# A change to a kernel

A Trainium2 kernel in Tile for eight cores. Each change is traced through the code before it is run; then its result is given, and at the end why.

## The inputs

From the reference program:

~~~python
kernel_name = 'mk_adaln_d1_jaxref_r2_8eb56f'
_drawn_inputs = setup_float32
def setup_float32(seed: int=0):
    np.random.seed(seed)
    _w = jnp.asarray
    def _L0_attn_setup():
        import jax, jax.numpy as jnp
        import numpy as np
        DIM = 512
        EPS = 1e-12
        def _rmsnorm(x, gamma):
            norm = jnp.sqrt(jnp.sum(x * x, axis=-1, keepdims=True))
            scale = jnp.asarray(np.sqrt(x.shape[-1]), x.dtype)
            return x / jnp.maximum(norm, EPS) * scale * gamma
        key = jax.random.key(0)
        k1, k2, k3 = jax.random.split(key, 3)
        b, n, d = (2, 2048, DIM)
        x = jax.random.normal(k1, (b, n, d), dtype=jnp.float32)
        w_qkva = jax.random.normal(k2, (3 * d, d), dtype=jnp.float32) * (1.0 / np.sqrt(d))
        gamma = jnp.ones((d,), dtype=jnp.float32)
        return {'x': x, 'gamma': gamma, 'w_qkva': w_qkva}
    _L0_attn_in = _L0_attn_setup()
    def _L0_ffn_setup():
        import jax, jax.numpy as jnp
        import numpy as np
        K = 2
        CAP_FACTOR = 1.25
        key = jax.random.key(0)
        ks = jax.random.split(key, 6)
        B, T, C, H, E = (8, 1024, 512, 2048, 8)
        return {'x': jax.random.normal(ks[0], (B, T, C), dtype=jnp.float32), 'Wr': jax.random.normal(ks[1], (C, E), dtype=jnp.float32) * 0.02, 'W1': jax.random.normal(ks[2], (E, C, H), dtype=jnp.float32) * 0.02, 'b1': jax.random.normal(ks[3], (E, H), dtype=jnp.float32) * 0.02, 'W2': jax.random.normal(ks[4], (E, H, C), dtype=jnp.float32) * 0.02, 'b2': jax.random.normal(ks[5], (E, C), dtype=jnp.float32) * 0.02}
    _L0_ffn_in = _L0_ffn_setup()
    _L0_c = _w((lambda *s: np.random.randn(*s).astype(np.float32) * 0.05)(4, 512))
    _L0_wmod = _w((lambda *s: np.random.randn(*s).astype(np.float32) * 0.05)(512, 6 * 512) * 512 ** (-0.5))
    _d = {'L0_attn_x': _L0_attn_in['x'], 'L0_attn_gamma': _L0_attn_in['gamma'], 'L0_attn_w_qkva': _L0_attn_in['w_qkva'], 'L0_ffn_Wr': _L0_ffn_in['Wr'], 'L0_ffn_W1': _L0_ffn_in['W1'], 'L0_ffn_b1': _L0_ffn_in['b1'], 'L0_ffn_W2': _L0_ffn_in['W2'], 'L0_ffn_b2': _L0_ffn_in['b2'], 'L0_c': _L0_c, 'L0_wmod': _L0_wmod}
    _x0 = _d['L0_attn_x']
    _d['L0_attn_x'] = jax.random.normal(jax.random.fold_in(jax.random.key(0), 1), (4, 2048, 512), dtype=_x0.dtype)
    del _x0
    return _d
def setup_float32(seed=0):
    import zlib
    import numpy as np
    out = dict(_drawn_inputs(seed))
    spreads = {'L0_attn_gamma': (1.0, 0.2)}
    factors = {'L0_ffn_Wr': 4.154,
     'L0_ffn_W1': 4.39,
     'L0_ffn_b1': 8.0,
     'L0_ffn_W2': 3.63,
     'L0_ffn_b2': 26.619}
    for name, (base, spread) in spreads.items():
        noise = np.random.default_rng([zlib.crc32(name.encode()), seed]).standard_normal(out[name].shape)
        drawn = base * np.exp(spread * noise) if base else spread * noise
        out[name] = jnp.asarray(drawn.astype(out[name].dtype))
    for name, factor in factors.items():
        out[name] = (out[name] * factor).astype(out[name].dtype)
    return out
def setup_inputs():
    return {k: jnp.asarray(v).astype(jnp.bfloat16) for k, v in setup_float32(0).items()}
~~~

## The kernel

This version passes the check below.

~~~python
import numpy as np
import concourse.bass as bass
from concourse import mybir
from concourse.libnrt import PhysicalAddress, logical_to_physical_core_id
from concourse.replica_groups import get_dma_mask_from_physical
F32 = mybir.dt.float32
F16 = mybir.dt.float16
BF16 = mybir.dt.bfloat16
I32 = mybir.dt.int32
ACT = mybir.ActivationFunctionType
ALU = mybir.AluOpType
AX = mybir.AxisListType
NB, T, D, E, H, CAP = 4, 2048, 512, 8, 2048, 320
NC = 8
TL = T // NC
SP = 107
NS = 3 * SP
ALL = ("core_a", "core_b", "hbm")
def input_shard_spec():
    return {
        "L0_attn_x": (None, ALL, None),
        "L0_ffn_W1": (ALL, None, None),
        "L0_ffn_b1": (ALL, None),
        "L0_ffn_W2": (ALL, None, None),
        "L0_ffn_b2": (ALL, None),
    }
def _tables():
    p = np.arange(128)
    t = np.arange(TL)
    f16, f32 = np.float16, np.float32
    r = np.arange(8)
    h128 = np.zeros((128, 128 + 2 * TL), f16)
    h128[:, 0:128] = np.eye(128)
    for j in range(2):
        h128[:, 128 + j * TL : 128 + (j + 1) * TL] = 2 * p[:, None] + j <= t[None, :]
    f128 = np.zeros((128, 128 + 8 + 8 + 3), f32)
    f128[:, 0:128] = np.eye(128)
    f128[:, 128:136] = r * NS - 1.0
    f128[:, 136:144] = -1e-6 * r
    f128[:SP, 144:147] = np.arange(SP)[:, None] + SP * np.arange(3)[None, :]
    f8 = np.broadcast_to(np.arange(NS)[None, :], (8, NS)).astype(f32).copy()
    h8 = np.zeros((8, 17), f16)
    h8[:, 0:8] = r[:, None] < r[None, :]
    h8[:, 8:16] = r[:, None] <= r[None, :]
    h8[:, 16] = 256.0 * r
    core = np.zeros((8, 128, 104), f32)
    for c in range(8):
        m = np.zeros((8, 8), f32)
        m[:, 0:4] = ((r > 0) & (r < c))[:, None]
        m[:, 4:8] = (r < c)[:, None]
        n = np.zeros((4, 8), f32)
        n[:] = (r > 0) & (r >= c)
        core[c, :, 0:64] = m.reshape(64)
        core[c, :, 64:96] = n.reshape(32)
        core[c, :, 96:104] = r < c
    return dict(h128=h128, f128=f128, f8=f8, h8=h8, core=core)
def kernel(tc, ins, outs):
    nc = tc.nc
    V, S, G, PE = nc.vector, nc.scalar, nc.gpsimd, nc.tensor
    out = outs[0]
    x_in, gamma, wqkva = ins["L0_attn_x"], ins["L0_attn_gamma"], ins["L0_attn_w_qkva"]
    wr_in, w1_in, b1_in = ins["L0_ffn_Wr"], ins["L0_ffn_W1"], ins["L0_ffn_b1"]
    w2_in, b2_in, c_in, wmod_in = ins["L0_ffn_W2"], ins["L0_ffn_b2"], ins["L0_c"], ins["L0_wmod"]
    tb = {k: nc.inline_tensor(v, name="tbl_" + k) for k, v in _tables().items()}
    Xd = [nc.dram_tensor(f"xd{b}", [8, 128, 1024], F16) for b in range(NB)]
    Yd = [nc.dram_tensor(f"yd{b}", [8, 3, SP, D], BF16) for b in range(NB)]
    with (
        tc.sbuf_pool(name="const", bufs=1) as K,
        tc.sbuf_pool(name="work", bufs=2) as W,
        tc.psum_pool(name="psum", bufs=2) as P,
    ):
        ev = [K.tile([64, 128], F32, name=f"ev{b}") for b in range(NB)]
        incs = [K.tile([8, TL], F16, name=f"inc{b}") for b in range(NB)]
        tots = [K.tile([8, 8], F32, name=f"tots{b}") for b in range(NB)]
        Ob = [K.tile([128, 7, 1024], BF16, name=f"Ob{i}") for i in range(2)]
        shared = [z[:] for z in ev + incs + tots + Ob] + [z[:] for z in Xd + Yd]
        pid = nc.sync.partition_id()
        xt = [K.tile([128, 2, D], BF16, name=f"x{b}") for b in range(NB)]
        def load(name, shape, dt, src, eng=None, **kw):
            t_ = K.tile(shape, dt, name=name, **kw)
            (eng or nc.sync).dma_start(out=t_[:], in_=src)
            return t_
        def loadx(b):
            nc.sync.dma_start(out=xt[b][:], in_=x_in[b].rearrange("(p j) d -> p j d", j=2))
        wraw = K.tile([128, 12, D], BF16, name="wraw", tag="w2")
        wqv = wqkva.rearrange("(m p) d -> p m d", p=128)
        def loadw(g):
            nc.sync.dma_start(out=wraw[:, 4 * g : 4 * g + 4, :], in_=wqv[:, 4 * g : 4 * g + 4, :])
        crow = load("crow", [4, D], BF16, c_in[:, :], eng=nc.scalar)
        loadx(0)
        id16t = load("id16", [128, 128], F16, tb["h128"][:, 0:128])
        wmv = wmod_in.rearrange("(k p) n -> p k n", p=128)
        wma = K.tile([128, 4, 1024], BF16, name="wma", tag="h1")
        nc.sync.dma_start(out=wma[:], in_=wmv[:, :, 0:1024])
        loadw(2)
        gT0 = load("gT0", [128, 4], BF16, gamma.rearrange("(k p) -> p k", p=128))
        loadw(1)
        loadw(0)
        loadx(1)
        f128 = load("f128", [128, 147], F32, tb["f128"][:, :])
        wmb = K.tile([128, 4, 2048], BF16, name="wmb", tag="w1")
        nc.sync.dma_start(out=wmb[:], in_=wmv[:, :, 1024:3072])
        wr0 = load("wr0", [128, 4, 8], BF16, wr_in.rearrange("(k p) e -> p k e", p=128))
        coret = K.tile([128, 104], F32, name="coret")
        nc.sync.dma_start(out=coret[:], in_=tb["core"][bass.ds(pid, 1), :, :].rearrange("o p f -> (o p) f"))
        loadx(2)
        Ut = load("U", [128, 2 * TL], F16, tb["h128"][:, 128:])
        f8 = load("f8", [8, NS], F32, tb["f8"][:, :])
        h8 = load("h8", [8, 17], F16, tb["h8"][:, :])
        b1T0 = load("b1T0", [128, 16], BF16, b1_in[0].rearrange("(k p) -> p k", p=128))
        b2T0 = load("b2T0", [128, 4], BF16, b2_in[0].rearrange("(k p) -> p k", p=128))
        loadx(3)
        id16, U = id16t[:], Ut[:].rearrange("p (j t) -> p j t", j=2)
        ident, rowadd, tie, slotv = f128[:, 0:128], f128[:, 128:136], f128[:, 136:144], f128[0:SP, 144:147]
        cM = coret[:, 0:64].rearrange("p (r i) -> p r i", r=8)
        cN = coret[:, 64:96].rearrange("p (i r) -> p i r", i=4)
        cB = coret[:, 96:104]
        ones32 = K.tile([128, 128], F32, name="ones32")
        zeros = K.tile([128, TL], F32, name="zeros")
        mhalf = K.tile([128, 2], F32, name="mhalf")
        idb = K.tile([128, 128], BF16, name="idb")
        gT = K.tile([128, 4], F32, name="gT")
        G.memset(mhalf[:], -0.5)
        G.memset(ones32[:], 1.0)
        G.memset(zeros[:], 0.0)
        dz = K.tile([128, 512], BF16, name="dz", tag="dz")
        V.memset(dz[:], 0.0)
        scT = K.tile([128, 4, 4], F16, name="scT")
        scB = K.tile([128, 4, 4, 128], F16, name="scB")
        modT = K.tile([128, 24, 4], F32, name="modT")
        Abc = K.tile([128, NB, D], F16, name="Abc", tag="Abc")
        Sbc = K.tile([128, NB, D], F16, name="Sbc", tag="Sbc")
        wT = K.tile([128, 4, 3 * D], F16, name="wT")
        gaT = K.tile([128, 4, 4], F32, name="gaT")
        gbT = K.tile([128, 4, 4], F32, name="gbT")
        gbb = K.tile([128, 4, 4], F32, name="gbb")
        gbB = K.tile([128, 2, D], F16, name="gbB")
        ones16 = K.tile([128, 128], F16, name="ones16")
        b2T = K.tile([128, 4], F32, name="b2T")
        G.memset(ones16[:], 1.0)
        A2s = K.tile([128, 4, 4], F32, name="A2s")
        b1T = K.tile([128, 16], F32, name="b1T")
        wrf = K.tile([128, 4, NB, 8], F32, name="wrf")
        wx = K.tile([128, 4, NB, 2, 8], F16, name="wx")
        wsum = K.tile([128, NB, 8], F32, name="wsum")
        cst = K.tile([128, NB, 8], F32, name="cst")
        x1 = [K.tile([128, 2, D], F16, name=f"x1_{b}") for b in range(NB)]
        st = [dict() for _ in range(NB)]
        def warm(n):
            pz = P.tile([128, 512], F32, name="pz", tag="mm", bufs=4)
            for _ in range(n):
                PE.matmul(pz[:], dz[:, 0:128], dz[:], start=True, stop=True)
        def silu_c():
            sig = K.tile([4, D], F32, name="sigc")
            S.activation(sig[:], crow[:], ACT.Sigmoid)
            V.tensor_copy(idb[:], id16)
            sc = K.tile([4, D], F16, name="sc")
            V.tensor_tensor(sc[:], crow[:], sig[:], ALU.mult)
            pt = P.tile([128, 4, 4], F16, name="tpc", tag="sm")
            for k in range(4):
                PE.transpose(pt[:, k, :], sc[:, k * 128 : (k + 1) * 128], id16[0:4, 0:4])
            V.tensor_copy(scT[:], pt[:])
            V.tensor_copy(scB[:], scT[:].unsqueeze(3).to_broadcast([128, 4, 4, 128]))
            V.tensor_copy(gT[:], gT0[:])
        def modbc(b):
            for n in range(2):
                pm = P.tile([128, D], F32, name="pmb", tag="mm", bufs=4)
                for k in range(4):
                    PE.matmul(pm[:], scB[:, k, b, :], wma[:, k, n * D : (n + 1) * D], start=k == 0, stop=k == 3)
                if n == 0:
                    S.copy(Sbc[:, b, :], pm[:])
                else:
                    S.activation(Abc[:, b, :], pm[:], ACT.Identity, bias=ones32[:, 0:1])
        def gbbc(b):
            src = gbb if b else gbT
            dg = W.tile([128, 4, 128], F16, name="dgb", bufs=1)
            G.tensor_tensor(dg[:], id16.unsqueeze(1).to_broadcast([128, 4, 128]), src[:, :, NB - 1].unsqueeze(2).to_broadcast([128, 4, 128]), ALU.mult)
            yield
            pg = P.tile([128, D], F32, name="pg", tag="mm", bufs=4)
            PE.matmul(pg[:], ones16[:], dg[:].rearrange("p k c -> p (k c)"), start=True, stop=True)
            S.copy(gbB[:, b, :], pg[:])
            yield
        def w_transposes(g):
            for h in range(2):
                pw = P.tile([128, 2, 4, 128], BF16, name="pw", tag="mm", bufs=4)
                for i in range(2):
                    k = 2 * h + i
                    for m in range(4):
                        PE.transpose(pw[:, i, m, :], wraw[:, 4 * g + m, k * 128 : (k + 1) * 128], idb[:])
                for i in range(2):
                    k = 2 * h + i
                    dst, src = wT[:, k, g * D : (g + 1) * D], pw[:, i].rearrange("p m c -> p (m c)")
                    if i or g == 0:
                        S.activation(dst, src, ACT.Copy, scale=gT[:, k : k + 1])
                    else:
                        V.tensor_scalar(dst, src, gT[:, k : k + 1], None, ALU.mult)
        def mod2():
            pm = P.tile([128, 16, 4], F32, name="pm", tag="sm")
            for m in range(16):
                for k in range(4):
                    PE.matmul(pm[:, m, :], wmb[:, k, m * 128 : (m + 1) * 128], scT[:, k, :], start=k == 0, stop=k == 3)
            S.copy(modT[:, 8:24, :], pm[:])
            yield
            sgn = W.tile([128, 4, 4], F32, name="sgn")
            V.tensor_scalar(sgn[:], modT[:, 8:12, :], 0.0, 2.0, ALU.is_ge, ALU.mult)
            mag = W.tile([128, 4, 4], F32, name="mag")
            V.scalar_tensor_tensor(mag[:], modT[:, 8:12, :], -1.0, modT[:, 8:12, :], ALU.mult, ALU.max)
            V.tensor_scalar(mag[:], mag[:], 0.25, None, ALU.max)
            V.scalar_tensor_tensor(gaT[:], sgn[:], -1.0, mag[:], ALU.add, ALU.mult)
            V.tensor_scalar(A2s[:], modT[:, 16:20, :], 1.0, None, ALU.add)
            bc = [128, 4, NB, 8]
            wrb = wr0[:].unsqueeze(2).to_broadcast(bc)
            V.tensor_tensor(wrf[:], wrb, A2s[:].unsqueeze(3).to_broadcast(bc), ALU.mult)
            V.tensor_copy(wx[:, :, :, 0, :], wrf[:])
            V.tensor_tensor(wx[:, :, :, 1, :], wrf[:], wx[:, :, :, 0, :], ALU.subtract)
            wsb = K.tile(bc, F32, name="wsb")
            G.tensor_tensor(wsb[:], wrb, modT[:, 12:16, :].unsqueeze(3).to_broadcast(bc), ALU.mult)
            sgb = W.tile([128, 4, 4], F32, name="sgb")
            G.tensor_scalar(sgb[:], modT[:, 20:24, :], 0.0, 2.0, ALU.is_ge, ALU.mult)
            G.tensor_scalar(sgb[:], sgb[:], -1.0, None, ALU.add)
            mgb = W.tile([128, 4, 4], F32, name="mgb")
            G.tensor_tensor(mgb[:], sgb[:], modT[:, 20:24, :], ALU.mult)
            G.tensor_scalar(mgb[:], mgb[:], 0.25, None, ALU.max)
            G.tensor_tensor(gbT[:], sgb[:], mgb[:], ALU.mult)
            G.tensor_copy(b1T[:], b1T0[:])
            G.tensor_copy(b2T[:], b2T0[:])
            G.tensor_tensor(gbb[:], gbT[:], b2T[:].unsqueeze(2).to_broadcast([128, 4, 4]), ALU.mult)
            yield
            pc = P.tile([128, 2, NB, 8], F32, name="pc", tag="sm")
            for n, src in enumerate((wrf, wsb)):
                for k in range(4):
                    PE.matmul(pc[:, n], ones32[:], src[:, k], start=k == 0, stop=k == 3)
            S.copy(wsum[:], pc[:, 0])
            V.tensor_tensor(cst[:], pc[:, 1], tie.unsqueeze(1).to_broadcast([128, NB, 8]), ALU.add)
            yield
        def gate(later, earlier):
            dep = mybir.DependencyInfo(mybir.DependencyClass.Sync, mybir.DependencyReason.DATA)
            tc.add_manual_dep(later.ins, earlier.ins.name, dep, reason="gate")
        def s1(b):
            src = xt[b]
            bs = W.tile([128, 2, 6], F32, name="bs")
            mv = W.tile([128, 2, 2], F32, name="mv")
            for j in range(2):
                V.bn_stats(bs[:, j, :], src[:, j, :])
            for j in range(2):
                V.bn_aggr(mv[:, j, :], bs[:, j, :])
            ve = W.tile([128, 2], F32, name="ve")
            V.tensor_scalar(ve[:], mv[:, :, 1], 1e-5, None, ALU.add)
            rs = W.tile([128, 2], F32, name="rs")
            G.tensor_tensor(rs[:], ve[:], mhalf[:], ALU.pow)
            yield
            nm = W.tile([128, 2], F32, name="nm")
            V.scalar_tensor_tensor(nm[:], mv[:, :, 0], -1.0, rs[:], ALU.mult, ALU.mult)
            h = W.tile([128, 2, D], F16, name="h")
            for j in range(2):
                if b:
                    S.activation(h[:, j, :], src[:, j, :], ACT.Identity, bias=nm[:, j : j + 1], scale=rs[:, j : j + 1])
                else:
                    V.tensor_scalar(h[:, j, :], src[:, j, :], rs[:, j : j + 1], nm[:, j : j + 1], ALU.mult, ALU.add)
            yield
            sq = W.tile([128, D], BF16, name="sq", bufs=1)
            n2 = W.tile([128, 2], F32, name="n2")
            for j in range(2):
                V.tensor_tensor(h[:, j, :], h[:, j, :], Abc[:, b, :], ALU.mult)
                V.tensor_tensor(h[:, j, :], h[:, j, :], Sbc[:, b, :], ALU.add)
                S.activation(sq[:], h[:, j, :], ACT.Square, accum_out=n2[:, j : j + 1])
                yield
            nx = W.tile([128, 2], F32, name="nx")
            V.tensor_scalar(nx[:], n2[:], 1e-24, None, ALU.max)
            rn = W.tile([128, 2], F32, name="rn")
            G.tensor_tensor(rn[:], nx[:], mhalf[:], ALU.pow)
            yield
            tp = P.tile([128, 4, 2, 128], F16, name="tp1", tag="tp")
            for j in range(2):
                V.tensor_scalar(h[:, j, :], h[:, j, :], rn[:, j : j + 1], float(np.sqrt(512.0)), ALU.mult, ALU.mult)
                for k in range(4):
                    PE.transpose(tp[:, k, j, :], h[:, j, k * 128 : (k + 1) * 128], id16)
                if j == 0:
                    yield
            hn = W.tile([128, 4, TL], F16, name="hn")
            S.copy(hn[:].rearrange("q k (p j) -> q k j p", j=2), tp[:])
            st[b]["hn"] = hn
            yield
        def s1x(b):
            tp = P.tile([128, 4, 2, 128], BF16, name="tpx", tag="tp")
            for j in range(2):
                for k in range(4):
                    PE.transpose(tp[:, k, j, :], xt[b][:, j, k * 128 : (k + 1) * 128], idb[:])
            xT = W.tile([128, 4, 2, 128], BF16, name="xT")
            S.copy(xT[:], tp[:])
            st[b]["xT"] = xT
        def s2(b):
            hn = st[b]["hn"]
            a = W.tile([128, 4, TL], F32, name="a", bufs=1)
            loc = W.tile([128, 4, TL], F16, name="loc")
            pr = W.tile([128, 4, TL], F16, name="pr")
            q = W.tile([128, 4, TL], F16, name="q")
            def mm(dst, m):
                for k in range(4):
                    PE.matmul(dst, wT[:, k, m * 128 : (m + 1) * 128], hn[:, k, :], start=k == 0, stop=k == 3)
            for k in range(4):
                pm = P.tile([128, 2, TL], F32, name="pak", tag="mm", bufs=4)
                mm(pm[:, 0, :], 8 + k)
                mm(pm[:, 1, :], 4 + k)
                S.activation(a[:, k, :], pm[:, 0, :], ACT.Sigmoid)
                V.tensor_tensor_scan(loc[:, k, :], a[:, k, :], pm[:, 1, :], 0.0, ALU.mult, ALU.add)
                V.tensor_tensor_scan(pr[:, k, :], a[:, k, :], zeros[:], 1.0, ALU.mult, ALU.add)
                yield
            mk = W.tile([128, 8], F32, name="mk")
            V.tensor_copy(mk[:, 0:4], pr[:, :, TL - 1])
            V.tensor_copy(mk[:, 4:8], loc[:, :, TL - 1])
            pk = P.tile([8, 128], F32, name="pk", tag="sm")
            PE.transpose(pk[:], mk[:], ident)
            msg = W.tile([8, 128], F32, name="msg")
            V.tensor_copy(msg[:], pk[:])
            send(b, 0, ev[b][:], msg[:], repeat="R i c -> S (R i) c")
            yield
            for h in range(2):
                pm = P.tile([128, 2, TL], F32, name="pq", tag="mm", bufs=4)
                mm(pm[:, 0, :], 2 * h)
                mm(pm[:, 1, :], 2 * h + 1)
                for i in range(2):
                    k = 2 * h + i
                    S.activation(q[:, k, :], pm[:, i, :], ACT.Copy, scale=gaT[:, k, b : b + 1])
                yield
            ql = W.tile([128, 4, TL], F16, name="ql")
            qp = W.tile([128, 4, TL], F16, name="qp")
            V.tensor_tensor(ql[:], q[:], loc[:], ALU.mult)
            st[b].update(ql=ql, qp=qp)
            yield
            V.tensor_tensor(qp[:], q[:], pr[:], ALU.mult)
            yield
        def s3(b):
            ql, qp, xT = st[b]["ql"], st[b]["qp"], st[b]["xT"]
            qlj = ql[:].rearrange("c k (p j) -> c k j p", j=2)
            qpj = qp[:].rearrange("c k (p j) -> c k j p", j=2)
            pl = P.tile([128, 2, 16], F32, name="pl", tag="sm")
            px = []
            for j in range(2):
                p_ = P.tile([128, D], F32, name="px", tag="mm", bufs=4)
                px.append(p_)
                PE.matmul(p_[:], idb[:], xt[b][:, j, :], start=True, stop=False)
                for k in range(4):
                    PE.matmul(p_[:, k * 128 : (k + 1) * 128], qlj[:, k, j, :], id16, start=False, stop=False)
                yield
            recv(b, 0, ev[b][:])
            ct = P.tile([128, 8, 8], F32, name="ct", tag="sm")
            PE.transpose(ct[:].rearrange("p r i -> p (r i)"), ev[b][:], ident[0:64, 0:64])
            cm = W.tile([128, 8, 8], F32, name="cm")
            V.tensor_tensor(cm[:].rearrange("p i r -> p r i"), ct[:], cM, ALU.mult)
            V.tensor_tensor(cm[:, 0:4], cm[:, 0:4], cN, ALU.add)
            sc9 = W.tile([128, 4, 8], F32, name="sc9")
            V.tensor_tensor_scan(
                sc9[:].rearrange("p k r -> p (k r)"), cm[:, 0:4].rearrange("p k r -> p (k r)"), cm[:, 4:8].rearrange("p k r -> p (k r)"), 0.0, ALU.mult, ALU.add
            )
            gc = sc9[:, :, 7]
            dgc = W.tile([128, 4, 128], F16, name="dgc")
            for k in range(4):
                V.tensor_scalar(dgc[:, k, :], id16, sc9[:, k, 7:8], None, ALU.mult)
            wc = W.tile([128, 4, 8], F16, name="wc")
            V.tensor_tensor(wc[:], wrf[:, :, b, :], gc.unsqueeze(2).to_broadcast([128, 4, 8]), ALU.mult)
            yield
            for j in range(2):
                for k in range(4):
                    PE.matmul(px[j][:, k * 128 : (k + 1) * 128], qpj[:, k, j, :], dgc[:, k, :], start=False, stop=k == 3)
            yield
            for j in range(2):
                for k in range(4):
                    PE.matmul(pl[:, j, :], xT[:, k, j, :], wx[:, k, b].rearrange("p h e -> p (h e)"), start=k == 0, stop=False)
                for k in range(4):
                    PE.matmul(pl[:, j, :], qlj[:, k, j, :], wx[:, k, b].rearrange("p h e -> p (h e)"), start=False, stop=False)
                for k in range(4):
                    PE.matmul(pl[:, j, 0:8], qpj[:, k, j, :], wc[:, k, :], start=False, stop=k == 3)
            yield
            bs = W.tile([128, 2, 6], F32, name="bs")
            mv = W.tile([128, 2, 2], F32, name="mv")
            for j in range(2):
                V.bn_stats(bs[:, j, :], px[j][:])
            for j in range(2):
                V.bn_aggr(mv[:, j, :], bs[:, j, :])
            ve = W.tile([128, 2], F32, name="ve")
            V.tensor_scalar(ve[:], mv[:, :, 1], 1e-5, None, ALU.add)
            rs = W.tile([128, 2], F32, name="rs")
            G.tensor_tensor(rs[:], ve[:], mhalf[:], ALU.pow)
            nm = W.tile([128, 2], F32, name="nm")
            V.tensor_scalar(nm[:], mv[:, :, 0], -1.0, None, ALU.mult)
            lr = W.tile([128, 2, 8], F32, name="lr")
            V.tensor_copy(lr[:], pl[:, :, 8:16])
            V.tensor_tensor(lr[:], pl[:, :, 0:8], lr[:], ALU.add)
            for j in range(2):
                V.scalar_tensor_tensor(lr[:, j, :], wsum[:, b, :], nm[:, j : j + 1], lr[:, j, :], ALU.mult, ALU.add)
            yield
            nmr = W.tile([128, 2], F32, name="nmr")
            V.tensor_tensor(nmr[:], nm[:], rs[:], ALU.mult)
            xr = W.tile([128, 2, D], F16, name="xr")
            for j in range(2):
                S.activation(xr[:, j, :], px[j][:], ACT.Identity, bias=nmr[:, j : j + 1], scale=rs[:, j : j + 1])
            l = W.tile([128, 2, 8], F32, name="l")
            for j in range(2):
                V.scalar_tensor_tensor(l[:, j, :], lr[:, j, :], rs[:, j : j + 1], cst[:, b, :], ALU.mult, ALU.add)
            mx = W.tile([128, 2, 8], F32, name="mx")
            for j in range(2):
                V.max(mx[:, j, :], l[:, j, :])
            m1 = mx[:, :, 0:1].to_broadcast([128, 2, 8])
            m2 = mx[:, :, 1:2].to_broadcast([128, 2, 8])
            sel = K.tile([128, 2, 8], F16, name=f"sel{b}")
            V.tensor_tensor(sel[:], l[:], m2, ALU.is_ge)
            yield
            pi = P.tile([8, TL], F32, name="pi", tag="sm")
            for j in range(2):
                PE.matmul(pi[:], sel[:, j, :], U[:, j, :], start=j == 0, stop=j == 1)
            it = W.tile([8, TL], F16, name="it")
            V.tensor_copy(it[:], pi[:])
            tl = W.tile([8, 1], F32, name="tl")
            V.tensor_copy(tl[:], pi[:, TL - 1 : TL])
            send(b, 1, incs[b][:], it[:], rearrange="R S t -> S R t")
            yield
            send(b, 3, Xd[b][:], xr[:].rearrange("p j d -> p (j d)"), repeat="R p f -> S R p f")
            send(b, 2, tots[b][:], tl[:], repeat="R e c -> S e (R c)")
            yield
            for j in range(2):
                S.copy(x1[b][:, j, :], px[j][:])
                yield
            oh1 = K.tile([128, 2, 8], F32, name=f"oh1_{b}")
            V.tensor_tensor(oh1[:], l[:], m1, ALU.is_equal)
            d = W.tile([128, 2, 8], F32, name="d")
            V.tensor_tensor(d[:], l[:], m1, ALU.subtract)
            s_ = W.tile([128, 2, 8], F32, name="s_")
            S.activation(s_[:], d[:], ACT.Sigmoid)
            om = W.tile([128, 2, 8], F32, name="om")
            V.tensor_scalar(om[:], s_[:], -1.0, 1.0, ALU.mult, ALU.add)
            V.reciprocal(om[:], om[:])
            ex = W.tile([128, 2, 8], F32, name="ex")
            V.tensor_tensor(ex[:], s_[:], om[:], ALU.mult)
            z = W.tile([128, 2], F32, name="z")
            V.tensor_reduce(z[:], ex[:], AX.X, ALU.add)
            V.reciprocal(z[:], z[:])
            pe_ = K.tile([128, 2, 8], F32, name=f"prob{b}")
            V.tensor_tensor(pe_[:], ex[:], z[:].unsqueeze(2).to_broadcast([128, 2, 8]), ALU.mult)
            st[b].update(sel=sel, oh1=oh1, prob=pe_)
            yield
        def s4(b):
            inc = incs[b]
            recv(b, 1, inc[:])
            po = P.tile([8, 2], F32, name="po", tag="sm")
            for i in range(2):
                PE.matmul(po[:, i : i + 1], h8[:, 8 * i : 8 * i + 8], inc[:, TL - 1 : TL], start=True, stop=True)
            of = W.tile([8, 2], F32, name="of")
            V.tensor_copy(of[:], po[:])
            g1 = W.tile([8, NS], F32, name="g1", bufs=1)
            V.tensor_scalar(g1[:], f8[:], of[:, 1:2], None, ALU.is_ge)
            oh = W.tile([8, 3, SP], F16, name="ohr")
            V.scalar_tensor_tensor(oh[:].rearrange("p s q -> p (s q)"), f8[:], of[:, 0:1], g1[:], ALU.is_ge, ALU.subtract)
            rh = W.tile([8, 2], F16, name="rh")
            V.tensor_copy(rh[:, 0:1], of[:, 0:1])
            G.tensor_copy(rh[:, 1:2], h8[:, 16:17])
            yield
            pa = P.tile([SP, 3, 2], F32, name="pa", tag="sm")
            for s in range(3):
                PE.matmul(pa[:, s, :], oh[:, s, :], rh[:], start=True, stop=True)
            thr = W.tile([SP, 3], F32, name="thr")
            V.tensor_tensor(thr[:], slotv, pa[:, :, 0], ALU.subtract)
            bas = W.tile([SP, 3], F32, name="bas")
            V.tensor_copy(bas[:], pa[:, :, 1])
            cnt = W.tile([SP, 3], F32, name="cnt")
            jk = W.tile([SP, TL], BF16, name="jk", bufs=1)
            for s in range(3):
                pb = P.tile([SP, TL], F32, name="pb", tag="sm" if s == 2 else "tp")
                PE.matmul(pb[:], oh[:, s, :], inc[:], start=True, stop=True)
                V.tensor_scalar(jk[:], pb[:], thr[:, s : s + 1], 0.0, ALU.is_le, ALU.add, accum_out=cnt[:, s : s + 1])
            tk = W.tile([SP, 3], F32, name="tk")
            V.tensor_tensor(tk[:], cnt[:], bas[:], ALU.add)
            ix = W.tile([SP, 3], I32, name="ix")
            V.tensor_scalar(ix[:], tk[:], float(T - 1), None, ALU.min)
            yield
            recv(b, 3, Xd[b][:])
            xg = W.tile([SP, 3, D], F16, name="xg")
            rows = Xd[b][:].rearrange("r p (j d) -> (r p j) d", j=2)
            for s in range(3):
                G.indirect_dma_start(xg[:, s, :], None, rows, bass.IndirectOffsetOnAxis(ap=ix[:, s : s + 1], axis=0))
            st[b]["xg"] = xg
            yield
        def s4b(b):
            xg = st[b]["xg"]
            hT = W.tile([128, 4, NS], BF16, name="hT")
            for h in range(2):
                tp = P.tile([128, 2, 324], F16, name="tp3", tag="tp")
                for i in range(2):
                    k = 2 * h + i
                    for s in range(3):
                        PE.transpose(tp[:, i, s * 108 : s * 108 + SP], xg[:, s, k * 128 : (k + 1) * 128], id16[0:SP, 0:SP])
                for i in range(2):
                    k = 2 * h + i
                    dst = hT[:, k, :].rearrange("c (s q) -> c s q", s=3)
                    src = tp[:, i].rearrange("c (s q) -> c s q", s=3)[:, :, 0:SP]
                    sc_, bi = A2s[:, k, b : b + 1], modT[:, 12 + k, b : b + 1]
                    if i:
                        S.activation(dst, src, ACT.Identity, bias=bi, scale=sc_)
                    else:
                        st[b]["hTi"] = V.tensor_scalar(dst, src, sc_, bi, ALU.mult, ALU.add)
                st[b]["hT"] = hT
                yield
        def s5(b):
            hT = st[b]["hT"]
            h1 = K.tile([128, 16, NS], BF16, name="h1", tag="h1")
            for m in range(16):
                ph = P.tile([128, NS], F32, name="ph", tag="mm", bufs=4)
                for k in range(4):
                    PE.matmul(ph[:], w1[:, k, m * 128 : (m + 1) * 128], hT[:, k, :], start=k == 0, stop=k == 3)
                S.activation(h1[:, m, :], ph[:], ACT.Relu, bias=b1T[:, m : m + 1])
                yield
            if b == NB - 1:
                ys = W.tile([SP, 3, D], BF16, name="ys")
                for t in range(3):
                    py = P.tile([SP, D], F32, name="py", tag="mm", bufs=4)
                    for k in range(16):
                        PE.matmul(py[:], h1[:, k, t * SP : (t + 1) * SP], w2[:, k, :], start=k == 0, stop=k == 15)
                        if k % 2 and k < 15:
                            yield
                    V.tensor_tensor(ys[:, t, :], py[:], gbB[0:SP, 0, :], ALU.mult)
                    V.tensor_tensor(ys[:, t, :], ys[:, t, :], gbB[0:SP, 1, :], ALU.add)
                    post(b, t, ys)
                    yield
                return
            yT = W.tile([128, 4, NS], BF16, name="yT", bufs=1)
            st[b]["yT"] = yT
            for c in range(4):
                py = P.tile([128, NS], F32, name="py", tag="mm", bufs=4)
                for k in range(16):
                    PE.matmul(py[:], w2[:, k, c * 128 : (c + 1) * 128], h1[:, k, :], start=k == 0, stop=k == 15)
                    if k % 4 == 3 and k < 15:
                        yield
                S.activation(yT[:, c, :], py[:], ACT.Identity, bias=gbb[:, c, b : b + 1], scale=gbT[:, c, b : b + 1])
                yield
        def post(b, t, ys):
            send(b, 4, Yd[b][:, t], ys[:, t, :], repeat="R p f -> S R p f")
            if t == 0:
                gate(cc.last_trigger, st[b - 2]["od"] if b >= 2 else st[b]["ob0"])
        def s5b(b):
            yT = st[b]["yT"]
            ys = W.tile([SP, 3, D], BF16, name="ys")
            for t in range(3):
                tp = P.tile([SP, 4, 128], BF16, name="tp4", tag="tp")
                for c in range(4):
                    PE.transpose(tp[:, c, :], yT[:, c, t * SP : (t + 1) * SP], idb[:])
                (V.tensor_copy if t == 1 else S.copy)(ys[:, t, :], tp[:].rearrange("p c d -> p (c d)"))
                post(b, t, ys)
                yield
        def s6(b):
            recv(b, 2, tots[b][:])
            om_ = W.tile([8, 8], F32, name="offm")
            V.tensor_tensor(om_[:], tots[b][:], cB[0:8, :], ALU.mult)
            o1 = W.tile([8, 1], F32, name="o1")
            V.tensor_reduce(o1[:], om_[:], AX.X, ALU.add)
            dg8 = W.tile([8, 8], F32, name="dg8")
            V.tensor_scalar(dg8[:], ident[0:8, 0:8], o1[:], None, ALU.mult)
            yield
            pp = P.tile([128, 2, 8], F32, name="pp", tag="sm")
            sel, oh1, prob = st[b]["sel"], st[b]["oh1"], st[b]["prob"]
            for j in range(2):
                for i in range(2):
                    PE.matmul(pp[:, j, :], U[:, i, :].rearrange("q (p j) -> q j p", j=2)[:, j, :], sel[:, i, :], start=i == 0, stop=False)
                PE.matmul(pp[:, j, :], ones32[0:8, :], dg8[:], start=False, stop=True)
            yield
            ke = W.tile([128, 2, 8], F32, name="ke")
            V.tensor_scalar(ke[:], pp[:], float(CAP), None, ALU.is_le)
            ro = W.tile([128, 2, 8], F32, name="ro")
            V.tensor_tensor(ro[:], pp[:], rowadd.unsqueeze(1).to_broadcast([128, 2, 8]), ALU.add)
            mk = W.tile([128, 2, 2, 8], F32, name="mk2")
            V.tensor_tensor(mk[:, 0], oh1[:], ke[:], ALU.mult)
            V.tensor_tensor(mk[:, 1], sel[:], ke[:], ALU.mult)
            V.tensor_tensor(mk[:, 1], mk[:, 1], mk[:, 0], ALU.subtract)
            tmp = W.tile([128, 2, 2, 8], F32, name="tmp2")
            V.tensor_tensor(tmp[:], mk[:], ro[:].unsqueeze(1).to_broadcast([128, 2, 2, 8]), ALU.mult)
            fi = W.tile([128, 2, 2], F32, name="fi")
            V.tensor_reduce(fi[:], tmp[:], AX.X, ALU.add)
            ci = K.tile([128, 2, 2], I32, name=f"ci{b}")
            V.tensor_copy(ci[:], fi[:])
            tmp3 = W.tile([128, 2, 2, 8], F32, name="tmp3")
            V.tensor_tensor(tmp3[:], mk[:], prob[:].unsqueeze(1).to_broadcast([128, 2, 2, 8]), ALU.mult)
            wt = K.tile([128, 2, 2], F32, name=f"wt{b}")
            V.tensor_reduce(wt[:], tmp3[:], AX.X, ALU.add)
            st[b].update(ci=ci, wt=wt)
            yield
        def s7(b):
            ci, wt = st[b]["ci"], st[b]["wt"]
            recv(b, 4, Yd[b][:])
            yrows = Yd[b][:].rearrange("r s p d -> (r s p) d")
            ob = K.tile([128, 2, D], BF16, name="ob", tag="Sbc")
            yg = K.tile([128, 2, 2, D], BF16, name="yg", tag="Abc")
            for j in range(2):
                for i in range(2):
                    G.indirect_dma_start(yg[:, j, i, :], None, yrows, bass.IndirectOffsetOnAxis(ap=ci[:, i, j : j + 1], axis=0))
            yield
            ow = Ob[b % 2]
            last = b == NB - 1
            flat = ob[:].rearrange("p j d -> p (j d)")
            for j in range(2):
                V.scalar_tensor_tensor(x1[b][:, j, :], yg[:, j, 0, :], wt[:, 0, j : j + 1], x1[b][:, j, :], ALU.mult, ALU.add)
                V.scalar_tensor_tensor(ob[:, j, :], yg[:, j, 1, :], wt[:, 1, j : j + 1], x1[b][:, j, :], ALU.mult, ALU.add)
            if last:
                collect([(cc.sems[7 * b + 5 + j], ow[:, :, j * D : (j + 1) * D], ob[:, j, :]) for j in range(2)])
            else:
                collect([(cc.sems[7 * b + 5], ow[:], flat)])
            nc.sync.dma_start(out=out[b, 0:TL].rearrange("(p j) d -> p (j d)", j=2), in_=flat)
            yield
        def collect(parts):
            for arm in tc.SwitchCoreId([mybir.EngineType.Pool], n=128):
                r = arm.logical % 8
                n = sum(get_dma_mask_from_physical(peer(arm, q).phys, arm.pa.phys).bit_count() for q in range(1, 8))
                to = peer(arm, 0)
                for sem, dst, src in parts:
                    if r:
                        cc.remote_dma(dst[:, r - 1, :], src, remote_sem=sem, pid=to.pnc, routing_id=to.rid, dma_engine_mask=get_dma_mask_from_physical(arm.pa.phys, to.phys))
                    else:
                        cc.wait_inc(sem, n, acquire=[dst])
        def peer(arm, r):
            log = arm.logical - arm.logical % 8 + r
            return PhysicalAddress.from_phys(logical_to_physical_core_id(log, arm.node_id_4), node_id=arm.node_id_4)
        def s8(b):
            for arm in tc.SwitchCoreId([mybir.EngineType.SP], n=128):
                if arm.logical % 8 == 0:
                    if b < NB - 1:
                        st[b]["od"] = nc.sync.dma_start(out=out[b, TL:].rearrange("(r p j) d -> p r (j d)", r=7, j=2), in_=Ob[b % 2][:])
                    else:
                        for j in range(2):
                            nc.sync.dma_start(out=out[b, TL:].rearrange("(r p j) d -> p r j d", r=7, j=2)[:, :, j, :], in_=Ob[b % 2][:, :, j * D : (j + 1) * D])
            yield
        with (
            tc.collective(replica_groups=[list(range(8))], shared_outs=shared, sems=7 * NB) as cc,
            tc.manual_schedule(),
        ):
            incv = {}
            def send(b, i, dst, src, **kw):
                incv[b, i] = incv.get((b, i), 0) + cc.remote_dma_broadcast_einops(dst, src, remote_sem=cc.sems[7 * b + i], **kw)
            def recv(b, i, dst):
                cc.wait_inc(cc.sems[7 * b + i], incv[b, i], acquire=[dst])
            gens = {}
            fns = dict(s1=s1, s2=s2, s3=s3, s4=s4, s4b=s4b, s5=s5, s5b=s5b, s6=s6, s7=s7, s8=s8)
            def adv(name, n=1):
                if name.startswith("warm."):
                    warm(int(name[5:]))
                    return True
                if name not in gens:
                    f, b = name.split(".")
                    gens[name] = fns[f](int(b))
                for _ in range(n):
                    if next(gens[name], 1) == 1:
                        return False
                return True
            def full(name):
                while adv(name):
                    pass
            def seq(*items):
                for it in items:
                    if isinstance(it, tuple):
                        adv(*it)
                    elif callable(it):
                        it()
                    else:
                        full(it)
            m2 = mod2()
            fns["s1x"] = lambda b: iter([s1x(b)])
            fns["m2"] = lambda b: m2
            fns["mb"] = lambda b: iter([modbc(b)])
            def obz(i):
                st[i]["ob0"] = nc.sync.dma_start(out=Ob[i][:].rearrange("p r f -> p (r f)"), in_=w1_in[0].rearrange("(p r) h -> p (r h)", r=4)[:, 0:7168])
                gate(st[i]["ob0"], st[0]["hTi"])
            fns["obz"] = lambda b: iter([obz(b)])
            fns["gb"] = gbbc
            fns["wt"] = lambda b: iter([w_transposes(b)])
            fns["sc"] = lambda b: iter([silu_c()])
            ORDER = """
                warm.6 sc.0 s1.0 mb.0 warm.4 *3xs1.0 wt.2 s1.0 wt.1 *2xs1.0 *4xs2.0 wt.0 s1x.0 s2.0 *2xm2.0 *2xs2.0 m2.0 mb.1
                *2xs2.0 *2xs3.0 s1.1 s3.0 warm.6 *2xs3.0 W mb.2 s3.0 warm.10 *5xs3.0 s1.1 mb.3 *5xs1.1 s4.0 *2xs2.1 *2xs4.0
                *7xs2.1 s1x.1 *2xs3.1 s3.0 *2xs4b.0 gb.0 s3.1 s5.0 obz.0 obz.1 s5.0 s1.2 s5.0 *2xs3.1 s5.0 gb.0 gb.1 s5.0 s3.1
                *2xs5.0 s1.2 s5.0 gb.1 s5.0 s3.1 s5.0 *2xs1.2 *2xs5.0 *4xs3.1 s5.0 s1.2 *2xs5.0 *2xs1.2 s5.0 s4.1 *2xs5.0 s2.2
                *2xs5.0 *2xs4.1 s5.0 s2.2 s5.0 s2.2 s5.0 s2.2 s5.0 s1x.2 *3xs5.0 s2.2 s5.0 s3.1 s5.0 *2xs2.2 s5.0 *2xs4b.1 s5.0
                *2xs2.2 s5.0 *2xs3.2 *2xs5.1 *3xs5b.0 s5.1 s3.2 *2xs5.1 s1.3 s5.1 *2xs3.2 *2xs5.1 s3.2 *2xs5.1 s1.3 *2xs5.1
                s3.2 s5.1 *2xs1.3 *2xs5.1 *4xs3.2 s5.1 s1.3 *2xs5.1 *2xs1.3 s5.1 s4.2 *2xs5.1 s2.3 *2xs5.1 *2xs4.2 s5.1 s2.3
                s5.1 s2.3 s5.1 s2.3 s1x.3 s5.1 s6.0 *2xs5.1 s2.3 s6.0 s5.1 s3.2 *2xs2.3 s5.1 *2xs4b.2 *2xs2.3 s6.0 s5.1 *2xs3.3
                *2xs5.2 *3xs5b.1 s5.2 s3.3 s5.2 s7.0 *2xs5.2 *2xs3.3 *2xs5.2 s3.3 *4xs5.2 s3.3 s5.2 s7.0 *2xs5.2 *4xs3.3 s5.2
                s8.0 *2xs5.2 s6.1 s5.2 s4.3 s5.2 s6.1 *2xs5.2 *2xs4.3 s5.2 s6.1 s5.2 s7.1 s5.2 s3.3 *6xs5.2 *2xs4b.3 s7.1 s5.2
                *2xs5.3 *3xs5b.2 s5.3 s8.1 s5.3 s6.2 *2xs5.3 s6.2 *2xs5.3 s6.2 s5.3 s6.3 *2xs5.3 s6.3 *2xs5.3 s6.3 s5.3 s7.2
                *4xs5.3 s7.2 *8xs5.3 s8.2 *14xs5.3 *2xs7.3 s8.3
            """
            for it in ORDER.split():
                if it == "W":
                    w1 = load("w1", [128, 4, H], BF16, w1_in[0].rearrange("(k p) h -> p k h", p=128), tag="w1")
                    w2 = load("w2", [128, 16, D], BF16, w2_in[0].rearrange("(k p) c -> p k c", p=128), tag="w2")
                elif it[0] == "*":
                    n, g = it[1:].split("x")
                    assert adv(g, int(n)), it
                else:
                    assert adv(it), it
            for name in list(gens):
                assert not adv(name), name
~~~

## The check

Each version is built for the chip and then run in the instruction-level simulator with its race detector on. The run must end, and the outputs must be finite and agree with the reference within bounds. A version can fail by a data race, a semaphore race, a deadlock, NaN or inf, wrong values, a read of memory that it has not written, or a refusal by the build. The simulator fills memory that was never written with NaN and refuses most reads of bytes that still belong to an earlier tile. Tile gives a tile its slot at its first write; tiles of one tag take their slots in the order in which the code first writes them, while other ready work may be reordered; a deadlock over slots is found when the kernel is built.

## Change 1, to the kernel above

~~~diff
--- before.py
+++ after.py
@@ -671,18 +671,19 @@
             fns["wt"] = lambda b: iter([w_transposes(b)])
             fns["sc"] = lambda b: iter([silu_c()])
             ORDER = """
-                warm.6 sc.0 s1.0 mb.0 warm.4 *3xs1.0 wt.2 s1.0 wt.1 *2xs1.0 *4xs2.0 wt.0 s1x.0 s2.0 *2xm2.0 *2xs2.0 m2.0 mb.1
-                *2xs2.0 *2xs3.0 s1.1 s3.0 warm.6 *2xs3.0 W mb.2 s3.0 warm.10 *5xs3.0 s1.1 mb.3 *5xs1.1 s4.0 *2xs2.1 *2xs4.0
-                *7xs2.1 s1x.1 *2xs3.1 s3.0 *2xs4b.0 gb.0 s3.1 s5.0 obz.0 obz.1 s5.0 s1.2 s5.0 *2xs3.1 s5.0 gb.0 gb.1 s5.0 s3.1
-                *2xs5.0 s1.2 s5.0 gb.1 s5.0 s3.1 s5.0 *2xs1.2 *2xs5.0 *4xs3.1 s5.0 s1.2 *2xs5.0 *2xs1.2 s5.0 s4.1 *2xs5.0 s2.2
-                *2xs5.0 *2xs4.1 s5.0 s2.2 s5.0 s2.2 s5.0 s2.2 s5.0 s1x.2 *3xs5.0 s2.2 s5.0 s3.1 s5.0 *2xs2.2 s5.0 *2xs4b.1 s5.0
-                *2xs2.2 s5.0 *2xs3.2 *2xs5.1 *3xs5b.0 s5.1 s3.2 *2xs5.1 s1.3 s5.1 *2xs3.2 *2xs5.1 s3.2 *2xs5.1 s1.3 *2xs5.1
-                s3.2 s5.1 *2xs1.3 *2xs5.1 *4xs3.2 s5.1 s1.3 *2xs5.1 *2xs1.3 s5.1 s4.2 *2xs5.1 s2.3 *2xs5.1 *2xs4.2 s5.1 s2.3
-                s5.1 s2.3 s5.1 s2.3 s1x.3 s5.1 s6.0 *2xs5.1 s2.3 s6.0 s5.1 s3.2 *2xs2.3 s5.1 *2xs4b.2 *2xs2.3 s6.0 s5.1 *2xs3.3
-                *2xs5.2 *3xs5b.1 s5.2 s3.3 s5.2 s7.0 *2xs5.2 *2xs3.3 *2xs5.2 s3.3 *4xs5.2 s3.3 s5.2 s7.0 *2xs5.2 *4xs3.3 s5.2
-                s8.0 *2xs5.2 s6.1 s5.2 s4.3 s5.2 s6.1 *2xs5.2 *2xs4.3 s5.2 s6.1 s5.2 s7.1 s5.2 s3.3 *6xs5.2 *2xs4b.3 s7.1 s5.2
-                *2xs5.3 *3xs5b.2 s5.3 s8.1 s5.3 s6.2 *2xs5.3 s6.2 *2xs5.3 s6.2 s5.3 s6.3 *2xs5.3 s6.3 *2xs5.3 s6.3 s5.3 s7.2
-                *4xs5.3 s7.2 *8xs5.3 s8.2 *14xs5.3 *2xs7.3 s8.3
+                warm.2 s1.0 *4xwarm.2 sc.0 s1x.0 s1.0 mb.0 *2xs1.0 wt.2 s1.0 mb.1 mb.2 s1.1 s1.0 s1.1 warm.2 s1.0 wt.1 *2xs1.1
+                s1.2 *3xs2.0 warm.2 s2.0 wt.0 m2.0 s1.2 warm.2 s2.0 m2.0 *2xs2.0 s1.2 s2.0 s1.2 m2.0 *2xs3.0 s1.1 s2.0 s3.0
+                mb.3 W s3.0 s1.1 s3.0 s1.1 s1.2 s3.0 s1x.1 gb.0 s3.0 warm.2 s1.2 s1.3 s3.0 *4xs2.1 s1x.3 gb.0 s1.3 s1.2 s3.0
+                s2.1 s4.0 s2.1 s4.0 *2xs2.1 s2.2 s3.0 s3.1 s3.0 s3.1 s2.1 s3.1 s2.2 s4.0 s2.2 *2xs3.1 *2xs4b.0 s2.2 *2xs5.0
+                s3.1 *3xs5.0 s1x.2 *2xs5.0 s3.1 s2.2 *4xs3.1 *2xs2.2 *2xs5.0 s2.2 s5.0 s6.0 s5.0 s3.0 s5.0 s4.1 *2xs5.0 s2.2
+                *3xs5.0 s4.1 s5.0 s1.3 s3.2 s5.0 *2xs3.2 s5.0 s1.3 s6.1 *5xs5.0 s3.2 s4.1 s6.0 s5.0 *2xs3.2 *2xs5.0 s1.3 obz.0
+                s3.2 s5.0 s4b.1 *2xs3.2 s5.0 s4b.1 *2xs3.2 *2xs5.0 s5.1 s1.3 obz.1 *3xs5.1 s6.0 *2xs5.1 s1.3 s5.1 s4.2 *3xs5.1
+                *2xs5b.0 *4xs5.1 s4.2 *2xs5.1 s4.2 s2.3 s5b.0 s2.3 s5.1 s3.1 s2.3 s5.1 s2.3 *4xs5.1 *4xs2.3 *2xs5.1 s3.3 s7.0
+                s3.3 s2.3 s3.3 s5.1 s4b.2 s5.1 *3xs3.3 *4xs5.1 s3.3 s4b.2 *2xs5.1 *3xs3.3 *2xs5.2 s6.1 *2xs5.2 s3.3 *3xs5.2
+                gb.1 s7.0 s4.3 *3xs5.2 *2xs5b.1 s5.2 s6.1 s4.3 *5xs5.2 s4.3 s3.2 s5.2 s3.3 s5b.1 *6xs5.2 *2xs4b.3 *3xs5.2 s7.1
+                *4xs5.2 s6.2 s5.2 s8.0 s5.2 s6.2 s7.1 gb.1 *2xs5.3 s5b.2 *7xs5.3 s6.3 s6.2 s8.1 *7xs5.3 s7.2 s5b.2 *6xs5.3 s7.2
+                *6xs5.3 s5b.2 s5.3 *2xs6.3 *3xs5.3 warm.2 *2xs5.3 s7.3 *3xs5.3 s8.2 s7.3 s5.3 *3xwarm.2 *2xs5.3 *2xwarm.2 s8.3
+                *2xwarm.2
             """
             for it in ORDER.split():
                 if it == "W":
~~~

### Trace

1. Hunks, in order. There is one hunk, the whole `ORDER` string.
   - Batches start earlier and overlap more: `s1.1` and `s1.2` run among `s1.0` and `s3.0`, and `s1x.3` comes before `s1x.2`.
   - `mb.*`, `W`, `gb.*` and `obz.*` move, and the `warm` items change.
   - The tail moves `s5b.2`, `s7.2`, `s7.3` and `s6.*` relative to `s5.3`.
   - Touched: work tags with two slots (`bs`, `mv`, `rs`, `h`, `hn`, `xT`, `l`, `ys`), one-slot tags (`w1`, `w2`, `h1`, `Abc`, `Sbc`, `yT`, `dgb`), PSUM tags `mm` (4), `sm` (2), `tp` (2), and semaphores `cc.sems[7*b+i]` through `incv`. No shape or index changes.

2. Yields per generator:
   - s1 7, s2 9, s3 12, s4 3, s4b 2, s5b 3, s6 3, s7 2, s8 1, m2 3, gb 2.
   - s5 is 16+16=32 for b<3 and 16+3*8=40 for b=3.
   - The new string's `s5.0` items sum to 32 and the `s5.3` items to 2+7+7+6+6+1+3+2+3+1+2=40.
   - `*4xwarm.2` splits on "x" into two parts; `adv` ignores n for warm and returns True. `assert adv(g, int(n))` therefore holds for these.

3. Do three overlapping s1 batches exhaust two slots?
   - `h`: the third (`s1.2` step 2) comes after `s1.0` step 7, the last read of the first. The fourth (`s1.3` step 2) comes after `s1.1` step 7.
   - `bs/mv/ve/rs` are shared with s3. Their order is s1.0, s1.1, s1.2, s3.0, s1.3, s3.1, s3.2, s3.3. The one two places back has had its last read each time: s1.0 step 2 before s1.2 step 1, s1.1 step 2 before s3.0 step 6, s3.0 step 7 before s3.1 step 6.
   - `hn`: the third is written in `s1.2` step 7, and `s2.0` step 7 is already past.
   - These tags close on program order.

4. Does `s1x.3` before `s1x.2` mix the `xT` slots? `st[b]["xT"] = xT` is kept per batch. The third tile follows `s3.0` step 5 (last read of batch 0), and the fourth follows `s3.1` step 5. No mix.

5. PSUM.
   - `px` holds two `mm` slots from s3 step 1 to step 11. Where the `px` of two batches overlap, `s3.0 s3.1 s3.0 s3.1`, step 10 frees one before s3.1 takes one, leaving room for a `pak` or `ph`.
   - `pl` is first written in step 5 and read in step 6; nothing using `sm` runs between for batches 0, 1, 2 or 3.
   - `tp1` is held over steps 6-7; for batch 2 only `tpx` of `s1x.3` comes between, which takes the second slot.

6. Reused large tiles.
   - `W` follows `wt.0` and the first m2 step, so `wraw` and `wmb` have no later readers in the code.
   - `mb.3` precedes the first `h1` write in `s5.0`.
   - `yg` (tag `Abc`) is first written in `s7.0`, after `s1.3` step 4.
   - `yT` of batch 1 is written at `s5.1` step 20, after `s5b.0` step 3; that of batch 2 at `s5.2` step 20, after `s5b.1` step 3, which comes at `s5.2` count 17.

7. Dataflow by name.
   - `gaT` (m2 step 2) precedes `s2.0` step 6. `qp` of batch 0 (`s2.0` step 9) precedes `s3.0` step 4; batch 1 is the same at `s2.1` step 9.
   - `sel/oh1/prob` (s3 step 12) precede s6 step 2 for every batch, although s6 step 1 now runs before it for 0 and 1. Step 1 needs only `tots`, sent in s3 step 9.
   - Gates: `obz.0` and `obz.1` precede `s5b.0`; `s8.0` precedes `s5b.2` step 1; `s8.1` precedes `s5.3` step 24.

8. Does every `recv` come after all of its sends? `send` does `incv[b, i] = incv.get((b, i), 0) + ...`, and `recv` passes `incv[b, i]` as it stands when traced. For i=4 there are three sends a batch, one for each t, from `post`.
   - Batch 0: `s5b.0` steps 1, 2, 3 all precede `s7.0` step 1. Full count.
   - Batch 1: `s5b.1` steps 1, 2, then 3 near `s5.2` count 17; `s7.1` step 1 comes at count 26. Full count.
   - Batch 2: the text is `*2xs5.3 s5b.2 *7xs5.3 s6.3 s6.2 s8.1 *7xs5.3 s7.2 s5b.2 *6xs5.3 s7.2 *6xs5.3 s5b.2`. At `s7.2` step 1 only t=0 has been posted. With u the increments of one post, the wait is for u, not 3u. t=1 is posted after the gathers, and t=2 after all of `s7.2`.
   - Batch 3: `s7.3` step 1 comes at `s5.3` count 34. The posts are at 24, 32 and 40, so the wait is for 2u and t=2 is missing.

9. What does the short wait let through? `s7` gathers from `yrows = Yd[b][:].rearrange("r s p d -> (r s p) d")`, a [8*3*107, 512] view, with rows `ci` = expert*321 + position-1.
   - Positions run to `CAP` = 320. Each of the 2048 tokens picks two of eight experts, averaging 512 per expert, so positions above 107 are used widely.
   - A position of 108..214 is slot t=1 of `Yd[2]`; 215..320 is t=2. `Yd[2]` is a DRAM tensor used by this batch alone, and only `send(b, 4, Yd[b][:, t], ...)` writes it.
   - Does some other line order the gather behind t=1 and t=2? `recv(b, 4, Yd[b][:])` is the only acquire of `Yd`, at the reduced count. In each core's program, `s7.2` precedes its later posts. t=2 is posted two `s7` steps later, after `collect`, whose `cc.wait_inc(sem, n, acquire=[dst])` on core 0 itself waits for the outputs computed from the gathered rows.
   - So the gather reads rows that were never written, the t=2 ones above all. The Trainium skill's DMA page says a DMA that reads what another DMA wrote is ordered only by waiting for that DMA's full semaphore count; that wait is absent here.

10. Secondary effects. A peer that passes its own short wait may post t=1 on the same semaphore before another core has received every t=0 increment, so a count of u can be met by a different mix. The later remote writes to `Yd[2]` are also unordered with the gathers. Both depend on timing. The unwritten rows are NaN in the simulator.

11. Ranking. The slots and PSUM banks checked close on program order. The faults are the partial counts in `s7.2` and `s7.3`. First met is `s7.2` step 1: its wait completes after t=0, and its gather touches `Yd[2]` bytes that no one has written. That is followed by NaN and, depending on schedule, a data or semaphore race report. The forecast is failure, by a read of never-written memory.

Verdict before the run: it reads memory that it has not written, or goes out of bounds (chance of passing: 3 in 100).

### Result

The version failed with a semaphore race.

~~~text
concourse.bass_interp.WorkerRaceCondition: Worker process crashed during simulation: 1 (exit code 1), 2 (exit code 1), 3 (exit code 1), 4 (exit code 1), 5 (exit code 1), 6 (exit code 1), 7 (exit code 1), 8 (exit code 1)
Worker 1 raised bass_rust.SemaphoreRace: core 6 (I-2854) increments semaphore 119:collective_18_88 from 20 to 22 and is ordered neither after Pool (I-8656)'s wait for it >= 16 nor after core 1 (I-2706) (incremented it to 2), core 5 (I-2706) (incremented it to 4), core 4 (I-2706) (incremented it to 6), core 7 (I-2706) (incremented it to 8), core 6 (I-2706) (incremented it to 10), core 2 (I-2706) (incremented it to 12), core 3 (I-2706) (incremented it to 14), core 0 (I-2706) (incremented it to 16), which that wait counted: on hardware it may land first and be what that wait saw instead.
(The other workers' errors are in this exception's `raised`, and on stderr.)
~~~

## Trying a fix

Step 8 found it. `collective_18_88` is likely slot 7*2+4; Pool (I-8656)'s wait for 16 counts eight I-2706 increments, one post, and core 6's I-2854 (20 to 22) belongs to a later one. `s7.2` and `s7.3` must follow their third post, for 48.

~~~diff
--- before.py
+++ after.py
@@ -682,6 +682,6 @@
                 s3.3 s2.3 s3.3 s5.1 s4b.2 s5.1 *3xs3.3 *4xs5.1 s3.3 s4b.2 *2xs5.1 *3xs3.3 *2xs5.2 s6.1 *2xs5.2 s3.3 *3xs5.2
                 gb.1 s7.0 s4.3 *3xs5.2 *2xs5b.1 s5.2 s6.1 s4.3 *5xs5.2 s4.3 s3.2 s5.2 s3.3 s5b.1 *6xs5.2 *2xs4b.3 *3xs5.2 s7.1
-                *4xs5.2 s6.2 s5.2 s8.0 s5.2 s6.2 s7.1 gb.1 *2xs5.3 s5b.2 *7xs5.3 s6.3 s6.2 s8.1 *7xs5.3 s7.2 s5b.2 *6xs5.3 s7.2
-                *6xs5.3 s5b.2 s5.3 *2xs6.3 *3xs5.3 warm.2 *2xs5.3 s7.3 *3xs5.3 s8.2 s7.3 s5.3 *3xwarm.2 *2xs5.3 *2xwarm.2 s8.3
+                *4xs5.2 s6.2 s5.2 s8.0 s5.2 s6.2 s7.1 gb.1 *2xs5.3 s5b.2 *7xs5.3 s6.3 s6.2 s8.1 *7xs5.3 s5b.2 *6xs5.3
+                *6xs5.3 s5b.2 s5.3 s7.2 *2xs6.3 *3xs5.3 warm.2 *2xs5.3 s7.2 *3xs5.3 s8.2 s5.3 *3xwarm.2 *2xs5.3 s7.3 *2xwarm.2 s7.3 s8.3
                 *2xwarm.2
             """
~~~

`s7.2` now starts after three `s5b.2` steps, and `s7.3` after all 40 `s5.3` steps, so both waits ask for 48 and no post is left outside. `s8.2` still follows `s7.2`, and `yg` and `ob` keep their batch order. The gates and step totals are unchanged. What remains is a fault elsewhere in the reordered schedule that the first error hid; the other receives already follow all their sends, which makes a pass likely. Chance of passing: 86 in 100.

The patched version passed the check.

The run confirms that the reported race is gone; the patched version was not run on a chip. The patch cures the fault: both `recv` calls take in all three posts of their batch. It gives up the change's overlap of `s7.2` with the last posts of `s5b.2`, and of `s7.3` with the tail of `s5.3`. The `s7.3` move was tested only together with the `s7.2` move, so it is not proven alone.

## Why change 1 failed

A remote increment that a wait did not count is safe only if it is ordered after that wait or after the increments counted; this rule is settled from the tools' source, and the message states it. Before the change, `*3xs5b.2` preceded both steps of `s7.2`, and `*14xs5.3` preceded `*2xs7.3`, so no post came later.

A chip would be harmed: the gather reads the rows of `Yd[b]` that `ci` names, which can be late ones, and the late rows have no wait, so stale or unwritten rows can reach the output. No chip run shows it.

The trace in hindsight. The cause was reached in step 8, and its counts hold. Step 11 went wrong in the ranking. It put "a read of never-written memory" first and left the semaphore race as something "depending on schedule".

Step 10 had already described the reported event, a t=1 post whose increment can help meet a count of u. It then set that aside as timing. The detector reports a remote increment that nothing orders against the wait, whichever way it lands. The read of never-written bytes in steps 9 and 11 is not what the printed message reports; that message is worker 1's alone. For a peer's rows nothing fixes when its later posts land against the gather, so those rows may be unwritten at the gather but need not be.

Step 9 is also wrong that the `cc.wait_inc(sem, n, acquire=[dst])` in `collect` itself waits on core 0. That call only declares a count; this core's later reads and writes of `dst` wait for it.

The second short wait, in `s7.3`, does not appear in the printed message; the other workers' errors are not printed.

To carry over. When a schedule string is reordered and a wait's count is accumulated as sends are traced, count the posts that precede each `recv`. A post left out of the count is a semaphore race when its increment is ordered neither after the wait nor after the increments that the wait counted. Here that was so for a peer's later post, and the rows of the posts left out had no wait before the read.
